# A change to a kernel

A Trainium2 kernel in raw Bass. Each change is traced through the code before it is run; then its result is given, and at the end why.

## The inputs

From the reference program:

~~~python
kernel_name = 'mk_decoder_preln_d1_seqx_r4_3bfc90'
~~~

The reference program's inputs, by name, type and shape:

~~~text
x: float32 [8, 256, 256]
ctx_1024: float32 [8, 256, 256]
L0_attn_in_proj_w: float32 [1160, 256]
L0_attn_conv_w: float32 [640, 4]
L0_attn_conv_b: float32 [640]
L0_attn_dt_bias: float32 [8]
L0_attn_A_log: float32 [8]
L0_attn_D: float32 [8]
L0_attn_ssm_norm_w: float32 [512]
L0_attn_out_proj_w: float32 [256, 512]
L0_attn_rms_w: float32 [256]
L0_attn_fc1_w: float32 [2048, 256]
L0_attn_fc2_w: float32 [256, 1024]
L0_xattn_igate_w: float32 [4, 768]
L0_xattn_igate_b: float32 [4]
L0_xattn_fgate_w: float32 [4, 768]
L0_xattn_fgate_b: float32 [4]
L0_xattn_out_w: float32 [256]
L0_ffn_w_gate: float32 [704, 256]
L0_ffn_w_up: float32 [704, 256]
L0_ffn_w_down: float32 [256, 704]
~~~

## The kernel

This version passes the check below. Parts that the changes do not touch are left out, as marked.

~~~python
from contextlib import ExitStack
import concourse.bass as bass
from concourse import mybir
F32 = mybir.dt.float32
I32 = mybir.dt.int32
BF16 = mybir.dt.bfloat16
ALU = mybir.AluOpType
ACT = mybir.ActivationFunctionType
AX = mybir.AxisListType
P = 128
B, S, D = 8, 256, 256
C = S // P
T = B * C
KD = D // P
DI = 2 * D
NH, HD, NS = 8, 64, 64
CONV = 4
NCH = (DI + 2 * NS) // P
DIN = 2 * DI + 2 * NS + NH
HM = 4 * D
KM = HM // P
XH, XD = 4, 64
FF = 704
KF = -(-FF // P)
GU_ROWS = 2 * FF // P
FFN_W = GU_ROWS * D + KD * FF
QB = 16
LN_EPS = 1e-5
GRID = 1.5 * 2.0 ** 22
SHRINK = 1.0 - 2.0 ** -22
MASKED = -1e30
LEAD = 8
COUNTS = {
    "project": ("x_in0 x_in1 ln_stats ln_mv ln_ve ln_rstd u_ready u_saved u_read uT_ps uT_ready uT_used xbc_ps "
        "xpad_ready conv_step conv_ready silu_ready xsT_ps xs_saved z_ps z_saved dt_ps dt_saved g_ps g_saved"),
    "scan": ("ramp_ready seg_ps seg_read decay_ready m_ready dtx_ready edtx_ready g01_ready y_ps dx_ready "
        "off_ready y_sum y_sum2 yg_ready ms_ready ms_mean rs_ready ygT_ps ygT_ready o_ps u2_ready ms2_ready "
        "ms2_mean rs2_ready xn_ready xnT_ps xnT_ready xu_ready"),
    "mlp": ("wq_step x_u k_in0 k_in1 fc1_ps gate_ready hid_ready fc2_ps x1_ready q_stats q_mv_ready q_ve_ready q_rstd_ready "
        "q_ready qT_ps qT_ready qT_kept gates_ps gates_saved"),
    "mlstm": ("half_ps r_in0 r_in1 in0 in1 v_in0 v_in1 arg0_ps arg1_ps w0_exp w1_exp qk_ps w_ready num_ps post h_read c_ready sq_ready v_ready "
        "v_mean v_rstd hn_ready hn_scaled x2_ready"),
    "ffn": ("f_stats f_mv_ready f_ve_ready f_rstd_ready xf_norm xq_step xT_ps xT_ready gu_ps sg_ready h_prod "
        "hq_step h_lifted x_lifted hT_ps hT_ready dn_ps y_ready y_out0 y_out1"),
}
class Shared:
    pass
def row(buf, i):
    return buf[:, bass.ds(i, 1), :].rearrange("p o c -> p (o c)")
def inner(ap, n):
    return ap.unsqueeze(len(ap.shape)).to_broadcast([*ap.shape, n])
def middle(ap, n):
    return ap.unsqueeze(1).to_broadcast([ap.shape[0], n, ap.shape[1]])
def carry(eng, m):
    eng.sem_inc(m.carried, 1)
def depth_of(stages):
    return max(lag for _, lag in stages)
def step(units, stages, s):
    for stage, lag in stages:
        if 0 <= s - lag < units:
            stage(s - lag, (s - lag) % 2)
def steady(eng, units, stages, start, end):
    loops = (end - start) // 2
    if loops:
        with eng.Fori(0, loops) as j:
            for q in range(2):
                for stage, lag in stages:
                    stage(2 * j + (start + q - lag), (start + q - lag) % 2)
    for s in range(start + 2 * loops, end):
        step(units, stages, s)
def pipeline(eng, units, stages):
    depth = depth_of(stages)
    for s in range(depth):
        step(units, stages, s)
# ... lines 75 to 91 stand in the diff
    ctx = ExitStack()
    with ctx:
        scope = [ctx]
        def sb(name, shape, dt=F32):
            return scope[-1].enter_context(nc.sbuf_tensor(name, shape, dt))
        def plain(names):
            return {n: ctx.enter_context(nc.semaphore(n)) for n in names.split()}
        def counting(names):
            made = plain(names)
            m.to_raise += made.values()
            return made
        ps = ctx.enter_context(nc.psum_tensor("ps", [P, 8, 512], F32))
        bank = [ps[:, k, :] for k in range(8)]
        m = Shared()
        m.nc, m.a, m.out, m.sb, m.plain, m.bank, m.ps = nc, a, out, sb, plain, bank, ps
        m.to_raise = []
        m.counts = {phase: counting(names) for phase, names in COUNTS.items()}
        m.carried = plain("carried")["carried"]
        m.later_in = plain("later_in")["later_in"]
        m.x_res = sb("x_res", [P, T, D])
        m.u_res = sb("u_res", [P, T, D])
        m.xnT = sb("xnT", [P, B, KD * S])
        m.w_out = sb("w_out", [P, DI // P, D])
        m.w_fc1 = sb("w_fc1", [P, KD, 2 * HM])
        m.norm_w = sb("norm_w", [P, DI // P])
        m.rms_w = sb("rms_w", [P, KD])
        m.conv_w = sb("conv_w", [P, NCH, CONV])
        m.conv_b = sb("conv_b", [P, NCH])
        m.head_c = sb("head_c", [P, 3, NH])
        m.gate_w = sb("gate_w", [P, 6, 2 * XH])
        m.gate_kv = sb("gate_kv", [P, KD, 2 * XH])
        m.gate_b = sb("gate_b", [P, 2 * XH])
        m.out_w = sb("out_w", [P, D])
        m.ident = sb("ident", [P, P])
        m.le = sb("le", [P, P])
        m.gt = sb("gt", [P, P])
        m.causal = sb("causal", [P, 3, P])
        m.ident_h = sb("ident_h", [P, P], BF16)
        m.masked_h = sb("masked_h", [P, P], BF16)
        m.minus_half = sb("minus_half", [P, 16])
        m.grid_bias = sb("grid_bias", [P, 1])
        m.minus_one = sb("minus_one", [P, P], BF16)
        def phase(*fns):
            inner_scope = ExitStack()
            with inner_scope:
                scope.append(inner_scope)
                for fn in fns:
                    if isinstance(fn, tuple):
                        phase(*fn)
                    else:
                        fn(m)
                scope.pop()
        def allot_mamba(m):
            m.zs = sb("zs", [P, T, DI])
            m.xs = sb("xs", [P, T, DI])
            m.scores = sb("scores", [P, B, 3 * P])
            m.dt_raw = sb("dt_raw", [P, T, NH])
            m.dt = sb("dt", [P, T, NH])
            m.da = sb("da", [P, T, NH])
            m.decay_to_end = sb("decay_to_end", [P, T, NH])
            m.decay_from_start = sb("decay_from_start", [P, T, NH])
        def allot_mlstm(m):
            m.w_fc2 = sb("w_fc2", [P, KM, D])
            m.w_gu = sb("w_gu", [P, KD, 2 * FF])
            m.w_dn = sb("w_dn", [P, KF, D])
            m.graw = sb("graw", [P, T, 2 * XH])
            m.a_tok = sb("a_tok", [P, C * B * XH])
            m.nm_tok = sb("nm_tok", [P, C * B * XH])
        def allot_ffn_w(m):
            m.ffn_w = sb("ffn_w", [P, FFN_W])
        phase(allot_mamba, (project,), (time_steps,), (scan,))
        if stop == "scan":
            phase(dump_u)
            return
        if stop == "mlp":
            phase(allot_mlstm, (allot_ffn_w, (mlp,), (gates,)), (dump,))
            return
        if stop == "mlstm":
            phase(allot_mlstm, (allot_ffn_w, (mlp,), (gates,)), (mixer_and_ffn,))
            return
        phase(allot_mlstm, (allot_ffn_w, (mlp,), (gates,)), (mixer_and_ffn,))
def dump(m):
    nc = m.nc
    s = m.plain("dumped")
    with nc.Block() as block:
        @block.sync
        def _(sp):
            sp.dma_start(m.out.rearrange("t p d -> p t d"), m.x_res[:]).then_inc(s["dumped"], 16)
            sp.wait_ge(s["dumped"], 16)
def dump_u(m):
    nc = m.nc
    s = m.plain("dumped added")
    with nc.Block() as block:
# ... lines 185 to 188 left out
        def _(sp):
            sp.wait_ge(s["added"], 1)
            sp.dma_start(m.out.rearrange("t p d -> p t d"), m.x_res[:]).then_inc(s["dumped"], 16)
            sp.wait_ge(s["dumped"], 16)
# ... lines 193 to 217 left out
def project(m):
# ... lines 219 to 239 left out
    with nc.Block() as block:
        @block.sync
        def _(sp):
            src = m.a["x"].rearrange("(t p) d -> p t d", p=P)
            def load_x(b, p):
                sp.wait_ge(x_in[p], LEAD + 8 * b - 8 * p)
                here = bass.ds(C * b, C)
                sp.dma_start(m.x_res[:, here, :], src[:, here, :]).then_inc(x_in[p], 16)
            pipeline(sp, B, [(load_x, 0)])
            for dst, name in m.LATER:
                sp.dma_start(dst[:], m.a[name]).then_inc(m.later_in, 16)
        @block.vector
        def _(dve):
# ... lines 253 to 271 left out
            def convolve(tiles):
                def stage(b, p):
                    dve.wait_ge(t["taps_in"], 16 * len(TAPS))
                    dve.wait_ge(s["silu_ready"], LEAD + NCH * (b - 1))
                    for tap in range(CONV):
                        for k in tiles:
# ... lines 278 to 285 left out
                            ins = dve.scalar_tensor_tensor(conv[:, p, k, :], xpad[:, p, k, tap:tap + S],
# ... lines 287 to 300 left out
            pipeline(dve, B, [(dt_rows, 3), (convolve([0, 1]), 2), (apply, 1), (convolve([2, 3]), 2), (scores, 3),
                              (convolve([4]), 2), (stats, 0)])
        @block.gpsimd
        def _(pool):
# ... lines 305 to 311 left out
            pipeline(pool, B, [(rstds, 0)])
        @block.tensor
        def _(pe):
# ... lines 315 to 362 left out
            pipeline(pe, B, [(channels, 2), (score, 3), (rows, 2), (turn_x(0), 3), (turn_u, 1), (turn_x(1), 3)])
        @block.scalar
        def _(act):
# ... lines 366 to 415 left out
            pipeline(act, B, [*both, (gate(0), 2), (gate(1), 2), (save_x(0), 3), (turned, 1), (save_x(1), 3),
                              (keep, 1)])
def time_steps(m):
    nc, sb, bank = m.nc, m.sb, m.bank
    W = T * NH
    flat = lambda t: t[:].rearrange("p t h -> p (t h)")
    neg_a = sb("neg_a", [P, NH])
    work = [sb(f"sp{k}", [P, W]) for k in range(4)]
    s = m.plain("ts_dve ts_act ts_pe")
    with nc.Block() as block:
        @block.vector
        def _(dve):
# ... lines 428 to 431 left out
            dve.tensor_tensor(m.da[:], m.dt[:], middle(neg_a[:], T), ALU.mult).then_inc(s["ts_dve"], 1)
# ... lines 433 to 446 left out
def softplus_steps(dve, done, exp_done, out, x, work, sign, before=0):
    absx, e, s2, acc = (w[:] for w in work)
    n = 0
    def step(ins):
        nonlocal n
        n += 1
        ins.then_inc(done, 1)
        dve.wait_ge(done, before + n)
    step(dve.scalar_tensor_tensor(absx, x, -1.0, x, ALU.mult, ALU.max))
    dve.wait_ge(exp_done, 1)
    step(dve.tensor_scalar(s2, e, 2.0, None, ALU.add))
    step(dve.reciprocal(acc, s2))
    step(dve.tensor_tensor(e, e, acc, ALU.mult))
    step(dve.tensor_tensor(s2, e, e, ALU.mult))
    TERMS = 8
    step(dve.tensor_scalar(acc, s2, 1.0 / (2 * TERMS + 1), None, ALU.mult))
    for k in range(TERMS - 1, 0, -1):
        step(dve.scalar_tensor_tensor(acc, acc, 1.0 / (2 * k + 1), s2, ALU.add, ALU.mult))
    step(dve.scalar_tensor_tensor(acc, acc, 1.0, e, ALU.add, ALU.mult))
    step(dve.tensor_scalar(absx, x, sign, 0.0, ALU.mult, ALU.max))
    step(dve.scalar_tensor_tensor(out, acc, 2.0, absx, ALU.mult, ALU.add))
    if sign < 0:
        step(dve.tensor_scalar(out, out, -1.0, None, ALU.mult))
    return n
def scan(m):
# ... lines 472 to 489 left out
    with nc.Block() as block:
        @block.gpsimd
        def _(pool):
# ... lines 493 to 520 left out
            pipeline(pool, B, [(ramps, 0), (skips, 1), (norm_gate, 2), (norm_sum, 4)])
        @block.tensor
        def _(pe):
# ... lines 524 to 570 left out
            pipeline(pe, B, [
# ... lines 572 to 575 left out
        def _(act):
# ... lines 577 to 616 left out
            pipeline(act, B, [
# ... lines 618 to 621 left out
        def _(dve):
# ... lines 623 to 666 left out
            pipeline(dve, B, [
# ... lines 668 to 672 left out
class Quantiser:
# ... lines 674 to 684 left out
    def step(self, k, unit, x):
        dve, done = self.dve, self.done
        away = self.lifted is not None
        blocks = lambda t: t.rearrange("p (n q) -> p n q", q=QB)
        v, g, amax, scale, inv = self.v[:], self.g[:], self.amax[:], self.scale[:], self.inv[:]
        base = LEAD + (self.STEPS_AWAY if away else self.STEPS) * unit
        if away and k == 5:
            return
        if k > 0 and not (away and k == 6):
            dve.wait_ge(done, base + (k if k <= 5 or not away else k - 1))
        if k == 0:
            dve.tensor_reduce(amax, blocks(x), AX.X, ALU.max, apply_absolute_value=True).then_inc(done, 1)
        elif k == 1:
            dve.tensor_scalar(scale, amax, 1.0 / 6.0, 1e-12, ALU.mult, ALU.max).then_inc(done, 1)
        elif k == 2:
            dve.reciprocal(inv, scale).then_inc(done, 1)
        elif k == 3:
            dve.scalar_tensor_tensor(blocks(v), inner(inv, QB), SHRINK, blocks(x), ALU.mult, ALU.mult).then_inc(done, 1)
        elif k == 4:
            dve.tensor_scalar(g.bitcast(I32), v.bitcast(I32), 0x7F800000, None, ALU.bitwise_and).then_inc(done, 1)
        elif k == 5:
            dve.tensor_scalar(g, g, 1.0, GRID, ALU.max, ALU.mult).then_inc(done, 1)
        elif k == 6:
            if away:
                dve.wait_ge(self.lifted, LEAD + unit + 1)
            dve.scalar_tensor_tensor(v, g, self.lift, v, ALU.add, ALU.add).then_inc(done, 1)
        elif k == 7:
            dve.scalar_tensor_tensor(v, g, self.lift, v, ALU.add, ALU.subtract).then_inc(done, 1)
        else:
            dve.scalar_tensor_tensor(blocks(x), blocks(v), -1.0, inner(scale, QB), ALU.mult, ALU.mult).then_inc(done, 1)
def mlp(m):
# ... lines 716 to 728 left out
    UNIT = FFN_W // B
    wq = Quantiser(nc.vector, s["wq_step"], "wq", sb, UNIT)
    k_in = (s["k_in0"], s["k_in1"])
    with nc.Block() as block:
        @block.sync
        def _(sp):
            sp.dma_start(m.w_fc2[:], m.a["w_fc2"]).then_inc(t["fc2_in"], 16)
            def load_k(b, p):
                sp.wait_ge(s["gates_ps"], LEAD + b - 1)
                sp.dma_start(kT[:, p, :, :], m.a["ctxT"][:, :, bass.ds(b * S, S)]).then_inc(k_in[p], 16)
            pipeline(sp, B, [(load_k, 0)])
        @block.tensor
        def _(pe):
# ... lines 742 to 780 left out
            pipeline(pe, B, [
# ... lines 782 to 784 left out
        def _(act):
# ... lines 786 to 796 left out
            pipeline(act, B, [
# ... lines 798 to 800 left out
        def _(pool):
# ... lines 802 to 811 left out
            pipeline(pool, B, [(add_mamba, 0), (rstds, 1)])
        @block.vector
        def _(dve):
# ... lines 815 to 850 left out
            def weights(first, end):
                def stage(b, p):
# ... lines 853 to 855 left out
                    for k in range(first, end):
                        wq.step(k, b, m.ffn_w[:, bass.ds(b * UNIT, UNIT)])
# ... lines 858 to 860 left out
            pipeline(dve, B, [
                (pair(0), 0), (weights(0, 3), 1), (pair(1), 0), (weights(3, 5), 1), (pair(2), 0), (weights(5, 7), 1),
                (pair(3), 0), (weights(7, 9), 1), (residual, 1), (gate_rows, 2), (norm, 1)])
def gates(m):
    nc, sb, bank = m.nc, m.sb, m.bank
    ROWS = B * XH
# ... lines 867 to 889 left out
    with nc.Block() as block:
# ... lines 891 to 894 left out
        def _(dve):
# ... lines 896 to 902 left out
            def step(ins):
                nonlocal n
                n += 1
                ins.then_inc(s["gt_dve"], 1)
                dve.wait_ge(s["gt_dve"], n)
            dve.wait_ge(s["gt_pe"], 1)
            dve.tensor_copy(igT[:], bank[0][0:ROWS, 0:S])
            step(dve.tensor_copy(lfT[:], bank[1][0:ROWS, 0:S]))
            dve.wait_ge(s["gt_ones"], 1)
            step(dve.tensor_tensor_scan(cs[:], ones[:], lfT[:], 0.0, ALU.mult, ALU.add))
            step(dve.scalar_tensor_tensor(aT[:], cs[:], -1.0, lfT[:], ALU.mult, ALU.add))
            step(dve.tensor_tensor(aT[:], aT[:], igT[:], ALU.add))
            step(dve.tensor_tensor_scan(R[:], aT[:], aT[:], -3e38, ALU.max, ALU.max))
            step(dve.tensor_tensor(nm[:], cs[:], R[:], ALU.add))
            m.nm_at = n
            step(dve.tensor_copy(parts[:, 0, :], R[:]))
            step(dve.tensor_tensor(rest[:, 0, :], R[:], parts[:, 0, :], ALU.subtract))
            step(dve.tensor_copy(parts[:, 1, :], rest[:, 0, :]))
            step(dve.tensor_tensor(rest[:, 1, :], rest[:, 0, :], parts[:, 1, :], ALU.subtract))
            step(dve.tensor_copy(parts[:, 2, :], rest[:, 1, :]))
            m.parts_at = n
            dve.tensor_scalar(m.out_w[:], m.out_w[:], 1.0, None, ALU.add)
            dve.wait_ge(s["gt_pe"], 2)
            dve.tensor_copy(m.a_tok[:], bank[2][:, 0:C * ROWS])
            dve.tensor_scalar(m.nm_tok[:], bank[3][:, 0:C * ROWS], 1e-8, None, ALU.add)
        @block.scalar
        def _(act):
            act.wait_ge(s["gt_dve"], 2)
            act.activation(work[1][:], work[0][:], ACT.Exp, scale=-1.0).then_inc(s["gt_act"], 1)
            def save(n):
                dst = groups[n][1]
                act.wait_ge(s["w_turned"], n + 1)
                act.activation(dst, bank[4 + n % 4][0:dst.shape[0], 0:dst.shape[1]], ACT.Copy).then_inc(s["w_saved"], 1)
            for n in range(BETWEEN):
                save(n)
            act.wait_ge(s["gt_dve"], m.nm_at)
            act.activation(nm[:], nm[:], ACT.Exp, scale=-1.0).then_inc(s["gt_act"], 1)
            for n in range(BETWEEN, len(groups)):
                save(n)
        @block.sync
        def _(sp):
            sp.wait_ge(s["gt_dve"], m.parts_at)
            sp.dma_start(m.rows_dram, parts[:]).then_inc(s["gt_row"], 16)
            sp.wait_ge(s["gt_row"], 16)
        @block.tensor
        def _(pe):
            pe.wait_ge(s["gt_dve"], m.lf_at)
            for c in range(C):
                pe.transpose(bank[0][0:ROWS, c * P:(c + 1) * P], ig[:, c, :], m.ident[:])
                last = pe.transpose(bank[1][0:ROWS, c * P:(c + 1) * P], lf[:, c * ROWS:(c + 1) * ROWS], m.ident[:])
            last.then_inc(s["gt_pe"], 1)
            def turn(n):
                if n >= 4:
                    pe.wait_ge(s["w_saved"], n - 3)
                for k, src in enumerate(groups[n][0]):
                    last = pe.transpose(bank[4 + n % 4][0:src.shape[1], k * P:(k + 1) * P], src, m.ident[:])
                last.then_inc(s["w_turned"], 1)
            for n in range(BETWEEN):
                turn(n)
            pe.wait_ge(s["gt_act"], 2)
            for c in range(C):
                pe.transpose(bank[2][:, c * ROWS:(c + 1) * ROWS], aT[:, c * P:(c + 1) * P], m.ident[0:ROWS, 0:ROWS])
                last = pe.transpose(bank[3][:, c * ROWS:(c + 1) * ROWS], nm[:, c * P:(c + 1) * P],
                                    m.ident[0:ROWS, 0:ROWS])
            last.then_inc(s["gt_pe"], 1)
            for n in range(BETWEEN, len(groups)):
                turn(n)
def mixer_and_ffn(m):
    nc, sb, bank, ps = m.nc, m.sb, m.bank, m.ps
    rmax = sb("rmax", [P, 2, XH * S], BF16)
    v = sb("v", [P, 2, C, XH * (XD + 1)])
    kT = sb("kT2", [P, 2, KD, S])
    qT = sb("qT2", [P, 2, KD, S])
    w0 = sb("w0", [P, 2, XH, S])
    w1 = sb("w1", [P, 2, XH, P])
    den = sb("den", [P, 2, C * XH])
    h = sb("h", [P, 2, C * XH, XD])
    sq = sb("sq", [P, C * XH, XD])
    mu = sb("h_mean", [P, C * XH])
    var = sb("var", [P, 2, C * XH])
    rv = sb("rv", [P, 2, C * XH])
# ... lines 984 to 990 stand in the diff
        return ap.rearrange("p (c h) -> p c h", c=C)
    HALF = FF // 2
    st = sb("f_st", [P, 2, 6])
    mv = sb("f_mv", [P, 2, 2])
    ve = sb("f_ve", [P, 2, 1])
    rstd = sb("f_rstd", [P, 2, 1])
    xf = sb("xf", [P, 2, D])
    xT = sb("xT", [P, 2, KD * P])
    sg = sb("sg", [P, FF])
    hf = sb("hf", [P, 2, FF])
    hT = sb("hT", [P, 2, KF, P])
    y = sb("y", [P, 2, D])
    f = m.counts["ffn"]
    y_out = (f["y_out0"], f["y_out1"])
    xq = Quantiser(nc.vector, f["xq_step"], "xq", sb, D, f["x_lifted"])
    hq = Quantiser(nc.vector, f["hq_step"], "hq", sb, FF, f["h_lifted"])
    with nc.Block() as block:
        @block.sync
        def _(sp):
            def load_r(b, p):
                sp.wait_ge(s["arg1_ps"], LEAD + b - 1)
                carry(sp, m)
                sp.dma_start(rmax[0:3, p, :].rearrange("j (h t) -> j h t", h=XH),
                             m.rows_dram[bass.ds(b * XH, XH), :, :].rearrange("h j t -> j h t")).then_inc(r_in[p], 16)
            def load_qk(b, p):
                sp.wait_ge(s["qk_ps"], LEAD + C * (b - 1))
                carry(sp, m)
                sp.dma_start(kT[:, p, :, :], m.a["ctxT"][:, :, bass.ds(b * S, S)]).then_inc(arrived[p], 16)
                sp.dma_start(qT[:, p, :, :].rearrange("p k t -> p (k t)"), row(m.xnT, b)).then_inc(arrived[p], 16)
            def load_v(b, p):
                sp.wait_ge(s["num_ps"], LEAD + b - 1)
                carry(sp, m)
                for c in range(C):
                    sp.dma_start(v[:, p, c, :].rearrange("p (h e) -> p h e", h=XH)[:, :, 0:XD],
                                 m.a["ctx"][bass.ds((C * b + c) * P, P), :].rearrange("p (h e) -> p h e", h=XH))\
                      .then_inc(v_in[p], 16)
            sp.wait_ge(t["ones_set"], 1)
            def store(t, p):
                sp.wait_ge(f["y_ready"], LEAD + t + 1)
# ... lines 1030 to 1037 stand in the diff
        def _(pe):
            def args(b, p):
                pe.wait_ge(r_in[p], LEAD + 8 * b + (16 - 8 * p))
                pe.wait_ge(s["w0_exp"], LEAD + b)
                r = rmax[:, p, :].rearrange("j (k par t) -> j par k t", par=2, k=2)
                for par in range(2):
                    pe.matmul(bank[par][:].rearrange("p (k t) -> p k t", k=2), m.minus_one[:], r[:, par], start=True,
                              stop=False, skip_group_check=True)
                    last = pe.matmul(bank[par][:].rearrange("p (k t) -> p k t", k=2)[:, :, 0:P], m.ident_h[:],
                                     middle(m.masked_h[:], 2), start=False, stop=True, skip_group_check=True)
                last.then_inc(s["arg0_ps"], 1)
                pe.wait_ge(s["w1_exp"], LEAD + b)
                for par in range(2):
                    pe.matmul(bank[2][:, par * S:(par + 1) * S].rearrange("p (k t) -> p k t", k=2), m.minus_one[:],
                              r[:, par, :, P:S], start=(par == 0), stop=False, skip_group_check=True)
                pe.matmul(bank[2][:].rearrange("p (h t) -> p h t", h=XH), m.ident_h[:], middle(m.masked_h[:], XH),
                          start=False, stop=True, skip_group_check=True).then_inc(s["arg1_ps"], 1)
            def scores(b, p, c, par):
                width = S - c * P
                lanes = slice(XD * par, XD * par + XD)
                to = bank[3 + par] if c == 0 else bank[5][:, par * S:]
                for k in range(KD):
                    last = pe.matmul(to[:, k * width:(k + 1) * width], kT[lanes, p, k, c * P:(c + 1) * P],
                                     qT[lanes, p, k, c * P:S], start=True, stop=True)
                return last
            def scores0(b, p):
                pe.wait_ge(s["w_ready"], LEAD + C * (b - 1) + 1)
                pe.wait_ge(arrived[p], LEAD + 2 * (8 * b + (16 - 8 * p)))
                scores(b, p, 0, 0)
                scores(b, p, 0, 1).then_inc(s["qk_ps"], 1)
            def scores1_even(b, p):
                pe.wait_ge(s["w_ready"], LEAD + C * b)
                scores(b, p, 1, 0).then_inc(s["half_ps"], 1)
            def scores1_odd(b, p):
                pe.wait_ge(s["half_ps"], LEAD + b + 1)
                scores(b, p, 1, 1).then_inc(s["qk_ps"], 1)
            def sums(b, p):
                pe.wait_ge(s["w_ready"], LEAD + C * (b + 1))
                pe.wait_ge(s["h_read"], LEAD + b)
                pe.wait_ge(v_in[p], LEAD + C * (8 * b + (16 - 8 * p)))
                for hd in range(XH):
                    i = 2 * (hd % 2) + hd // 2
                    cols = slice(hd * (XD + 1), (hd + 1) * (XD + 1))
                    pe.matmul(bank[6][:, cols], w0[:, p, i, 0:P], v[:, p, 0, cols], start=True, stop=True)
                    pe.matmul(bank[7][:, cols], w0[:, p, i, P:S], v[:, p, 0, cols], start=True, stop=False)
                    last = pe.matmul(bank[7][:, cols], w1[:, p, i, :], v[:, p, 1, cols], start=False,
                                     stop=True)
                last.then_inc(s["num_ps"], 1)
            def turn_x(t, p):
                pe.wait_ge(f["xq_step"], LEAD + Quantiser.STEPS_AWAY * (t + 1))
                pe.wait_ge(f["xT_ready"], LEAD + t)
                pe.wait_ge(s["w0_exp"], LEAD + B)
                for k in range(KD):
                    last = pe.transpose(bank[0][:, k * P:(k + 1) * P], xf[:, p, k * P:(k + 1) * P], m.ident[:])
                last.then_inc(f["xT_ps"], 1)
            def gate_up(t, p):
                pe.wait_ge(f["xT_ready"], LEAD + t + 1)
                pe.wait_ge(f["h_prod"], LEAD + t)
                pe.wait_ge(s["w1_exp"], LEAD + B)
                pe.wait_ge(s["w_ready"], LEAD + C * B)
                for j in range(4):
                    for k in range(KD):
                        last = pe.matmul(bank[1 + j][:, 0:HALF], xT[:, p, k * P:(k + 1) * P],
                                         m.w_gu[:, k, j * HALF:(j + 1) * HALF], start=(k == 0), stop=(k == KD - 1))
                last.then_inc(f["gu_ps"], 1)
            def turn_h(t, p):
                pe.wait_ge(f["hq_step"], LEAD + Quantiser.STEPS_AWAY * (t + 1))
                pe.wait_ge(f["hT_ready"], LEAD + t)
                pe.wait_ge(s["h_read"], LEAD + B)
                for k in range(KF):
                    w = min(P, FF - k * P)
                    last = pe.transpose(bank[5 + k // 4][0:w, (k % 4) * P:(k % 4 + 1) * P],
                                        hf[:, p, k * P:k * P + w], m.ident[:])
                last.then_inc(f["hT_ps"], 1)
            def down(t, p):
                pe.wait_ge(f["hT_ready"], LEAD + t + 1)
                pe.wait_ge(f["y_ready"], LEAD + t)
                for k in range(KF):
                    w = min(P, FF - k * P)
                    last = pe.matmul(bank[7][:, 0:D], hT[0:w, p, k, :], m.w_dn[0:w, k, :], start=(k == 0),
                                     stop=(k == KF - 1))
# ... lines 1119 to 1125 stand in the diff
                for c, (w, src_ps, done) in enumerate(((w0, s["arg0_ps"], s["w0_exp"]), (w1, s["arg1_ps"], s["w1_exp"]))):
                    act.wait_ge(s["num_ps"], LEAD + b - 1)
                    act.wait_ge(src_ps, LEAD + b + 1)
                    carry(act, m)
                    width = S - c * P
                    for i in range(XH):
                        par, k = i // 2, i % 2
                        src = bank[par][:, k * S:(k + 1) * S] if c == 0 else bank[2][:, i * P:(i + 1) * P]
                        at = c * B * XH + 2 * k + par
                        last = act.activation(w[:, p, i, :], src, ACT.Exp,
                                              bias=m.a_tok[:, bass.ds(b * XH + at, 1)])
                    last.then_inc(done, 1)
            def squares(b, p):
                act.wait_ge(s["c_ready"], LEAD + b + 1)
                act.wait_ge(s["v_ready"], LEAD + b)
                act.activation(sq[:].rearrange("p g e -> p (g e)"), h[:, p, :, :].rearrange("p g e -> p (g e)"),
                               ACT.Square).then_inc(s["sq_ready"], 1)
            def turned_h(t, p):
                act.wait_ge(f["hT_ps"], LEAD + t + 1)
                act.wait_ge(f["dn_ps"], LEAD + t - 1)
                flat = hT[:, p, :, :].rearrange("p k t -> p (k t)")
                w = FF - (KF - 1) * P
                act.activation(flat[:, 0:4 * P], bank[5][:], ACT.Copy)
                act.activation(flat[:, 4 * P:5 * P], bank[6][:, 0:P], ACT.Copy)
                act.activation(flat[0:w, 5 * P:6 * P], bank[6][0:w, P:2 * P], ACT.Copy).then_inc(f["hT_ready"], 1)
            def silu(t, p):
                act.wait_ge(f["gu_ps"], LEAD + t + 1)
                act.wait_ge(f["h_prod"], LEAD + t)
                act.activation(sg[:].rearrange("p (j n) -> p j n", j=2), ps[:, 1:3, 0:HALF], ACT.Silu)\
                   .then_inc(f["sg_ready"], 1)
            def turned_x(t, p):
                act.wait_ge(f["xT_ps"], LEAD + t + 1)
                act.wait_ge(f["gu_ps"], LEAD + t - 1)
                act.activation(xT[:, p, :], bank[0][:, 0:KD * P], ACT.Copy).then_inc(f["xT_ready"], 1)
            def lift_h(t, p):
                act.wait_ge(f["hq_step"], LEAD + Quantiser.STEPS_AWAY * t + 5)
                act.activation(hq.g[:], hq.g[:], ACT.Relu, bias=m.grid_bias[:], scale=GRID).then_inc(f["h_lifted"], 1)
            def lift_x(t, p):
                act.wait_ge(f["xq_step"], LEAD + Quantiser.STEPS_AWAY * t + 5)
# ... lines 1165 to 1171 stand in the diff
                n = C * b + c
                w, done = ((w0, s["w0_exp"]), (w1, s["w1_exp"]))[c]
                dve.wait_ge(s["qk_ps"], LEAD + n + 1)
                dve.wait_ge(done, LEAD + b + 1)
                for k in range(2 if c == 0 else 1):
                    mine = (w[:, p, 2 * k:2 * k + 2, :] if c == 0 else w[:, p, :, :]).rearrange("p k t -> p (k t)")
                    last = dve.scalar_tensor_tensor(mine, bank[3 + k if c == 0 else 5][:], XD ** -0.5, mine, ALU.mult,
                                                    ALU.mult)
                last.then_inc(s["w_ready"], 1)
            def normalise(b, p):
                sums = ps[:, 6:8, 0:XH * (XD + 1)].rearrange("p c (h e) -> p c h e", e=XD + 1)
                d = both(den[:, p, :])
                dve.wait_ge(s["num_ps"], LEAD + b + 1)
                dve.wait_ge(s["x2_ready"], LEAD + C * (b - 1))
                STEPS = 5
                base = LEAD + STEPS * b
                dve.tensor_scalar(d, sums[:, :, :, XD], -1.0, None, ALU.mult).then_inc(s["post"], 1)
                dve.wait_ge(s["post"], base + 1)
                dve.tensor_tensor(d, sums[:, :, :, XD], d, ALU.max).then_inc(s["post"], 1)
                dve.wait_ge(s["post"], base + 2)
                nm = m.nm_tok[:].rearrange("p (c r) -> p c r", c=C)[:, :, bass.ds(b * XH, XH)]
                dve.scalar_tensor_tensor(d, d, 1e-8, nm, ALU.add, ALU.max).then_inc(s["post"], 1)
                dve.wait_ge(s["post"], base + 3)
                dve.reciprocal(den[:, p, :], den[:, p, :]).then_inc(s["post"], 1)
                dve.wait_ge(s["post"], base + 4)
                hp = h[:, p, :, :]
                for c in range(C):
                    last = dve.tensor_tensor(hp[:, c * XH:(c + 1) * XH, :], sums[:, c, :, 0:XD],
                                             inner(den[:, p, c * XH:(c + 1) * XH], XD), ALU.mult)
                last.then_inc(s["h_read"], 1)
                dve.wait_ge(s["h_read"], LEAD + b + 1)
                dve.tensor_reduce(mu[:], hp, AX.X, ALU.add).then_inc(s["post"], 1)
                dve.wait_ge(s["post"], base + 5)
                dve.scalar_tensor_tensor(hp, inner(mu[:], XD), -1.0 / XD, hp, ALU.mult, ALU.add).then_inc(s["c_ready"], 1)
            def variance(b, p):
                dve.wait_ge(s["sq_ready"], LEAD + b + 1)
                dve.wait_ge(s["v_rstd"], LEAD + b - 1)
                dve.tensor_reduce(var[:, p, :], sq[:], AX.X, ALU.add).then_inc(s["v_ready"], 1)
            def scale(b, p):
                dve.wait_ge(s["v_rstd"], LEAD + b + 1)
                hp = h[:, p, :, :]
                dve.tensor_tensor(hp, hp, inner(rv[:, p, :], XD), ALU.mult).then_inc(s["hn_ready"], 1)
            def tile_stats(t, p):
                dve.wait_ge(s["x2_ready"], LEAD + t + C - p)
                carry(dve, m)
                dve.bn_stats(st[:, p, :], row(m.x_res, t)).then_inc(f["f_stats"], 1)
                dve.wait_ge(f["f_stats"], LEAD + t + 1)
                carry(dve, m)
                dve.bn_aggr(mv[:, p, :], st[:, p, :]).then_inc(f["f_mv_ready"], 1)
            def norm(t, p):
                dve.wait_ge(f["f_rstd_ready"], LEAD + t + 1)
                dve.wait_ge(f["xT_ps"], LEAD + t - 1)
                dve.tensor_scalar(xf[:, p, :], row(m.x_res, t), mv[:, p, 0:1], rstd[:, p, :], ALU.subtract, ALU.mult)\
                   .then_inc(f["xf_norm"], 1)
            def product(t, p):
                dve.wait_ge(f["sg_ready"], LEAD + t + 1)
                dve.wait_ge(f["hT_ps"], LEAD + t - 1)
                dve.tensor_tensor(hf[:, p, :].rearrange("p (j n) -> p j n", j=2), ps[:, 3:5, 0:HALF],
                                  sg[:].rearrange("p (j n) -> p j n", j=2), ALU.mult).then_inc(f["h_prod"], 1)
            def step_x(k):
                def stage(t, p):
                    if k == 0:
                        dve.wait_ge(f["xf_norm"], LEAD + t + 1)
                        dve.wait_ge(f["xq_step"], LEAD + Quantiser.STEPS_AWAY * t)
                    xq.step(k, t, xf[:, p, :])
                return stage
            def step_h(k):
                def stage(t, p):
                    if k == 0:
                        dve.wait_ge(f["h_prod"], LEAD + t + 1)
                        dve.wait_ge(f["hq_step"], LEAD + Quantiser.STEPS_AWAY * t)
                    hq.step(k, t, hf[:, p, :])
                return stage
            def output(t, p):
                dve.wait_ge(f["dn_ps"], LEAD + t + 1)
                dve.wait_ge(y_out[p], LEAD + 8 * t - 8 * p)
                dve.tensor_tensor(y[:, p, :], row(m.x_res, t), bank[7][:, 0:D], ALU.add).then_inc(f["y_ready"], 1)
            first = [stage for k in range(5) for stage in ((step_h(k), 3), (step_x(k), 1))]
# ... lines 1250 to 1256 stand in the diff
                pool.wait_ge(s["v_ready"], LEAD + b + 1)
                pool.wait_ge(s["hn_ready"], LEAD + b - 1)
                carry(pool, m)
                pool.tensor_scalar(var[:, p, :], var[:, p, :], 1.0 / XD, LN_EPS, ALU.mult, ALU.add).then_inc(s["v_mean"], 1)
                pool.wait_ge(s["v_mean"], LEAD + b + 1)
                pool.tensor_tensor(rv[:, p, :], var[:, p, :], m.minus_half[:, 0:C * XH], ALU.pow).then_inc(s["v_rstd"], 1)
            def residual(b, p):
                pool.wait_ge(s["hn_ready"], LEAD + b + 1)
                rows = h[:, p, :, :].rearrange("p (c h) e -> p c (h e)", c=C)
                pool.tensor_tensor(rows, rows, middle(m.out_w[:], C), ALU.mult).then_inc(s["hn_scaled"], 1)
                pool.wait_ge(s["hn_scaled"], LEAD + b + 1)
                here = m.x_res[:, bass.ds(C * b, C), :]
                pool.tensor_tensor(here, here, rows, ALU.add).then_inc(s["x2_ready"], C)
            pool.memset(rmax[:], 0.0)
            pool.memset(v[:], 1.0).then_inc(t["ones_set"], 1)
            def tile_rstd(t, p):
                pool.wait_ge(f["f_mv_ready"], LEAD + t + 1)
                carry(pool, m)
                pool.tensor_scalar(ve[:, p, :], mv[:, p, 1:2], LN_EPS, None, ALU.add).then_inc(f["f_ve_ready"], 1)
                pool.wait_ge(f["f_ve_ready"], LEAD + t + 1)
# ... lines 1277 to 1283 stand in the diff
    from concourse.bass_utils import run_bass_kernel_spmd
    x = {k: np.asarray(v) for k, v in inputs.items()}
    def columns(w):
        n, k = w.shape
        kt = -(-k // P)
        full = np.zeros((kt * P, n), w.dtype)
        full[:k] = w.T
        return full.reshape(kt, P, n).transpose(1, 0, 2)
    def tiles(v):
        return v.reshape(-1, P, *v.shape[1:]).swapaxes(0, 1)
    def spread(v):
        return np.broadcast_to(v, (P, *v.shape))
    ctx = x["ctx_1024"].reshape(T * P, D)
    arrays = {
        "x": x["x"].reshape(T * P, D),
        "ctx": ctx,
        "ctxT": columns(ctx),
        "w_in": columns(x["L0_attn_in_proj_w"]),
        "conv_w": tiles(x["L0_attn_conv_w"]),
        "conv_b": tiles(x["L0_attn_conv_b"]),
        "head_c": spread(np.stack([x["L0_attn_dt_bias"], x["L0_attn_A_log"], x["L0_attn_D"]])),
        "norm_w": tiles(x["L0_attn_ssm_norm_w"]),
        "rms_w": tiles(x["L0_attn_rms_w"]),
        "w_out": columns(x["L0_attn_out_proj_w"]),
        "w_fc1": columns(x["L0_attn_fc1_w"]),
        "w_fc2": columns(x["L0_attn_fc2_w"]),
        "gate_w": columns(np.concatenate([x["L0_xattn_igate_w"], x["L0_xattn_fgate_w"]])),
        "gate_b": spread(np.concatenate([x["L0_xattn_igate_b"], x["L0_xattn_fgate_b"]])),
        "out_w": spread(x["L0_xattn_out_w"]),
        "ffn_w": np.concatenate([tiles(np.concatenate([x["L0_ffn_w_gate"], x["L0_ffn_w_up"]])).reshape(P, -1),
                                 tiles(x["L0_ffn_w_down"]).reshape(P, -1)], axis=1),
    }
    arrays = {f"in_{k}": np.ascontiguousarray(v) for k, v in arrays.items()}
    nc = bacc.Bacc("TRN2", target_bir_lowering=False, num_devices=1)
    aps = {k[3:]: nc.dram_tensor(k, v.shape, mybir.dt.from_np(v.dtype), kind="ExternalInput").ap()
           for k, v in arrays.items()}
    out = nc.dram_tensor("out", (T, P, D), F32, kind="ExternalOutput").ap()
    build(nc, aps, out, STOP)
    r = run_bass_kernel_spmd(nc, [arrays], core_ids=[0])
    return r.results[0]["out"].reshape(B, S, D)
STOP = None
~~~

## The check

Each version is built for the chip and then run in the instruction-level simulator with its race detector on. The run must end, and the outputs must be finite and agree with the reference within bounds. A version can fail by a data race, a semaphore race, a deadlock, NaN or inf, wrong values, a read of memory that it has not written, or a refusal by the build. The simulator fills memory that was never written with NaN and refuses most reads of bytes that still belong to an earlier tile.

## Change 1, to the kernel above

~~~diff
--- before.py
+++ after.py
@@ -75,17 +75,15 @@
     steady(eng, units, stages, depth, units)
     for s in range(units, units + depth):
         step(units, stages, s)
-def pipelines(eng, units, stages, next_units, next_stages, overlap):
-    depth = depth_of(stages) if stages else 0
+def pipelines(eng, units, stages, next_units, next_stages, early, overlap):
+    depth = depth_of(stages)
     for s in range(depth):
         step(units, stages, s)
-    if stages:
-        steady(eng, units, stages, depth, units)
+    steady(eng, units, stages, depth, units - early)
     for s in range(overlap):
-        step(units, stages, units + s)
+        step(units, stages, units - early + s)
         step(next_units, next_stages, s)
-    if next_stages:
-        steady(eng, next_units, next_stages, overlap, next_units)
+    steady(eng, next_units, next_stages, overlap, next_units)
     for s in range(next_units, next_units + overlap):
         step(next_units, next_stages, s)
 def build(nc, a, out, stop=None):
@@ -984,7 +982,7 @@
     s = m.counts["mlstm"]
     arrived = (s["in0"], s["in1"])
     r_in = (s["r_in0"], s["r_in1"])
-    OVERLAP = 5
+    EARLY, OVERLAP = 2, 5
     v_in = (s["v_in0"], s["v_in1"])
     t = m.plain("ones_set")
     def both(ap):
@@ -1030,8 +1028,8 @@
                 sp.dma_start(m.out[bass.ds(t, 1), :, :].rearrange("o p d -> (o p) d"), y[:, p, :])\
                   .then_inc(y_out[p], 16)
             mixer = [(load_r, 0), (load_qk, 0), (load_v, 0)]
-            forward = [(store, 0)]
-            pipelines(sp, B, mixer, T, forward, OVERLAP)
+            forward = [(store, 5)]
+            pipelines(sp, B, mixer, T, forward, EARLY, OVERLAP)
             for each in y_out:
                 sp.wait_ge(each, LEAD + 16 * (T // 2))
         @block.tensor
@@ -1119,7 +1117,7 @@
                 last.then_inc(f["dn_ps"], 1)
             mixer = [(args, 0), (scores0, 0), (scores1_even, 0), (sums, 1), (scores1_odd, 0)]
             forward = [(turn_h, 4), (gate_up, 2), (down, 4), (turn_x, 1)]
-            pipelines(pe, B, mixer, T, forward, OVERLAP)
+            pipelines(pe, B, mixer, T, forward, EARLY, OVERLAP)
         @block.scalar
         def _(act):
             def exps(b, p):
@@ -1165,7 +1163,7 @@
                 act.activation(xq.g[:], xq.g[:], ACT.Relu, bias=m.grid_bias[:], scale=GRID).then_inc(f["x_lifted"], 1)
             mixer = [(exps, 0), (squares, 1)]
             forward = [(turned_h, 4), (lift_h, 3), (lift_x, 1), (silu, 2), (turned_x, 1)]
-            pipelines(act, B, mixer, T, forward, OVERLAP)
+            pipelines(act, B, mixer, T, forward, EARLY, OVERLAP)
         @block.vector
         def _(dve):
             def weights(b, p, c):
@@ -1250,7 +1248,7 @@
             last = [stage for k in range(6, 9) for stage in ((step_h(k), 3), (step_x(k), 1))]
             mixer = [(lambda b, p: weights(b, p, 0), 0), (variance, 2), (normalise, 1), (lambda b, p: weights(b, p, 1), 0), (scale, 2)]
             forward = [(product, 3), (norm, 1), *first, (output, 5), (tile_stats, 0), *last]
-            pipelines(dve, B, mixer, T, forward, OVERLAP)
+            pipelines(dve, B, mixer, T, forward, EARLY, OVERLAP)
         @block.gpsimd
         def _(pool):
             def rstds(b, p):
@@ -1277,7 +1275,7 @@
                 pool.tensor_tensor(rstd[:, p, :], ve[:, p, :], m.minus_half[:, 0:1], ALU.pow).then_inc(f["f_rstd_ready"], 1)
             mixer = [(rstds, 2), (residual, 2)]
             forward = [(tile_rstd, 0)]
-            pipelines(pool, B, mixer, T, forward, OVERLAP)
+            pipelines(pool, B, mixer, T, forward, EARLY, OVERLAP)
 def kernel(**inputs):
     import numpy as np
     import concourse.bacc as bacc
~~~

### Trace

**Step 1. The hunks.**
- `pipelines`: gains `early`, drops the guards for empty stage lists, ends the first `steady` at `units - early`, and runs overlap steps from `units - early + s`.
- Constants: `EARLY, OVERLAP = 2, 5`.
- sync: `store` lag 0 becomes 5 (`y`, `m.out`, `y_ready`, `y_out`).
- tensor: new call only; banks 0 to 7 of both halves now mix differently.
- scalar: new call; `sq`, `w0`, `w1`, `xT`, `hT`, `sg`.
- vector: new call; `h`, `den`, `x_res`, `xf`, `hf`.
- gpsimd: new call; `var`, `rv`, `x_res`, `ve`, `rstd`.

**Step 2. Does each unit still run exactly once?** B = 8, T = 16. The first `steady` now ends at 6 and the overlap covers mixer steps 6 to 10. The largest mixer lag is 2, so the last unit is at step 9, inside the range; step 10 is empty. On tensor, `steady(1, 6)` makes 2 loops (steps 1 to 4) and then step 5 alone; on vector, `steady(2, 6)` makes 2 loops exactly. The parity argument `(start + q - lag) % 2` keeps matching the unit, because j adds 2. The forward half runs steps 0 to 4 in the overlap, `steady(5, 16)` covers 5 to 14 in loops plus 15, and the tail covers 16 to 20. The largest forward lag is 5, so unit 15 ends at step 20. All units are covered.

**Step 3. Do the removed guards matter?** All five printed calls pass non-empty `mixer` and `forward`, and each has the new seven arguments. The other phases' printed calls are `pipeline(`, whose signature is unchanged.

**Step 4. Does the sync queue block?** Could `store(0)` stand before `load_r(6)` or `load_r(7)` and wait for `y_ready`, which needs the mixer's end? With lag 5, `step(next_units, next_stages, s)` for s = 0 to 4 gives s - 5 < 0, so nothing is issued. Loads 6 and 7 come at overlap s = 0 and 1. Stores 0 to 10 come in steps 5 to 15 and 11 to 15 in the tail. Each `y_out` receives 8 increments of 16, matching `LEAD + 16 * (T // 2)`. The line `forward = [(store, 5)]` closes it.

**Step 5. Overlap s = 0 (mixer step 6).** Vector: `weights(6,0)`, `variance(4)`, `normalise(5)`, `weights(6,1)`, `scale(4)`, then `tile_stats(0)`. The latter waits `x2_ready >= LEAD + t + C - p` = LEAD + 2, that is `residual(0)`, which ran at gpsimd step 2. For t = 1, p = 1 it is also LEAD + 2; for t = 2, LEAD + 4. So the threshold names batch t // 2 exactly and does not rely on the whole mixer being finished. Gpsimd: `rstds(4)`, `residual(4)`, `tile_rstd(0)`, which waits for the vector's `f_mv_ready` of the same s. No cycle there.

**Step 6. Overlap s = 1 (mixer step 7), the tightest one.**
Tensor: `args(7)` needs `w0_exp` LEAD + 7 (`exps(6)`); `scores0(7)` needs `w_ready` LEAD + 13 (`weights(6,0)`); `scores1_even(7)` needs LEAD + 14; `sums(6)` needs `h_read` LEAD + 6, given by `normalise(5)` at s = 0; `scores1_odd(7)`. Then `turn_x(0)` needs `xq_step` of tile 0 and `w0_exp` LEAD + 8.
Scalar: `exps(7)` needs `num_ps` LEAD + 6 (`sums(5)`) and the arguments; `squares(6)` needs `c_ready` LEAD + 7; then `lift_x(0)`, `turned_x(0)`.
Vector: `weights(7,0)`, `variance(5)`, `normalise(6)` (`num_ps` LEAD + 7, `x2_ready` LEAD + 10 from `residual(4)`), `weights(7,1)`, `scale(5)`, then `norm(0)` and the quantiser of tile 0, whose step 6 waits for `lift_x(0)`.
Is there a loop? The vector's `normalise(6)` needs only `sums(6)`, issued before `turn_x(0)`. The scalar's `squares(6)` needs only that `normalise`, before the vector's quantiser. `turn_x(0)` waits for the quantiser, which waits for `lift_x(0)`, which waits for quantiser step 4. `turned_x(0)` follows. It drains. On gpsimd, `rstds(5)` and `residual(5)` need `variance(5)` and `scale(5)`, and `scale(5)` needs only `rstds(5)`.

**Step 7. Overlap s = 2 and 3.** At s = 2 tensor runs `sums(7)` (`h_read` LEAD + 7 from `normalise(6)`), then `gate_up(0)` and `turn_x(1)`. `gate_up(0)` needs `xT_ready` LEAD + 1 (scalar, s = 1), `w1_exp` LEAD + 8 and `w_ready` LEAD + 16 (`weights(7,1)`, s = 1). Vector: `variance(6)`, `normalise(7)` needing `sums(7)` and `residual(5)`, `scale(6)`, then tile 1's quantiser. Scalar: `squares(7)`, `lift_x(1)`, `silu(0)`, `turned_x(1)`; `squares(7)` needs `normalise(7)` and `v_ready` LEAD + 7 from `variance(6)`, both ahead of the quantiser. At s = 3 the vector does `variance(7)` and `scale(7)`, gpsimd does `rstds(7)` and `residual(7)`, and `product(0)` waits for `silu(0)`. At s = 4 `turn_h(0)` needs `h_read` LEAD + 8, raised at s = 2. From s = 4 on no mixer unit remains.

**Step 8. PSUM banks, now that both halves are live together.** The PSUM page of the Trainium skill warns that two engines on one bank and quadrant collide and that no arbitration happens.
- Bank 0: `turn_x` waits `w0_exp` LEAD + B, after the last `exps` read.
- Banks 1 and 2: `gate_up` waits `w1_exp` LEAD + B; the preceding `w0_exp` wait on the same queue covers bank 1.
- Banks 3 and 4: `w_ready` LEAD + C * B, after the last `weights` read.
- Bank 5: `turn_h` comes after `gate_up` on the tensor queue, so that wait has passed.
- Banks 6 and 7: `turn_h` waits `h_read` LEAD + B; the increment is on the last read in `normalise(7)`, and `down` follows `turn_h`.

Does a later mixer write fall on a bank the forward half owns? After `turn_x(0)` the only mixer matmul left is `sums(7)`, on banks 6 and 7, before `turn_h(0)`. Accumulation bits are therefore safe as well: every forward group uses `start` in its own bank.

**Step 9. SBUF sharing.** `x_res` is the one buffer both halves touch: `residual(b)` writes rows 2b and 2b + 1, while `bn_stats`, `norm` and `output` read row t. While `tile_stats(0)` to `tile_stats(4)` run, `residual(4)` to `residual(7)` may be active, on rows 8 to 15; the rows read are 0 to 4. Tile 8 reads at step 8 and waits LEAD + 10, `residual(4)`. `norm` and `output` follow that wait on the vector queue. The quantisers, `xf`, `hf`, `st`, `mv` and `y` belong to the forward half alone; `h`, `var`, `rv` and `sq` to the mixer alone.

**Step 10. Semaphore counts and neighbours.** In this Block each count that is waited for is raised by one engine or by one DMA slot: `x2_ready` by gpsimd only, `h_read` by vector only. `y_out[p]` gets one store at a time, since `output` waits `LEAD + 8 * t - 8 * p` before reusing the slot: t = 2 asks LEAD + 16. New vector neighbours, such as `scale(5)` before `norm(0)`, share no data. Inside the forward half, stage order is unchanged, so its own waits keep their meaning.

**Step 11. Weighing.** No fault follows from the printed lines. The riskiest new access is `bn_stats` on `x_res` while `residual` still writes later rows, closed by `dve.wait_ge(s["x2_ready"], LEAD + t + C - p)`; next is `turn_x(0)` in bank 0, closed by `pe.wait_ge(s["w0_exp"], LEAD + B)`. The residual doubt is a blocking order across queues, which the walk of s = 0 to 3 did not find. The forecast is that the version passes.

Verdict before the run: it passes the check (chance of passing: 94 in 100).

### Result

The version passed the check.

## Why change 1 passed

A near version deadlocked:

~~~text
DeadlockException: Deadlock detected!
simulate(): machine quiescent with 5 timeline(s) still parked — deadlock:
  Core 0: PE waits for SP, SP waits for DVE, DVE waits for PE.
  The program has branches, so an instruction said to be still to come may never run.
  Core 0: PE is stuck at I-4875 (EventSemaphore, just before kernel.py:1042): r_in1 (Sem174) is 56 and must be >= 72. SP I-4589 (DMACopy, kernel.py:1011) would add 16, but comes 2 instructions after I-4586, where SP is stuck.
[cut]
~~~

From that version to this one:

~~~diff
--- before.py
+++ after.py
@@ -1029,5 +1029,5 @@
                   .then_inc(y_out[p], 16)
             mixer = [(load_r, 0), (load_qk, 0), (load_v, 0)]
-            forward = [(store, 0)]
+            forward = [(store, 5)]
             pipelines(sp, B, mixer, T, forward, EARLY, OVERLAP)
             for each in y_out:
~~~

The easiest break was on the sync queue, which issues in order. With `EARLY` = 2, loads 6 and 7 move into the overlap, as `step(units, stages, units - early + s)` for s = 0 and 1, each followed by a forward step. `forward = [(store, 5)]` keeps every store out of s = 0 to 4, so both loads go out first.

The near version has `(store, 0)`. After loads 6, `store(0)` waits for `y_ready` at `LEAD + 1`, raised by `output(0)`, five forward steps later on the vector queue. The message fits: `r_in1` stands at 56 = 8 + 3·16 (loads 1, 3, 5), and `args(7, 1)` wants 8 + 56 + 8 = 72. The missing DMACopy, likely `load_r(7)`, lies behind the wait where SP is stuck, likely `store(0)`. DVE waits for PE, likely in `weights(7, 0)`, ahead of `output(0)`. The message names the engines, not the last two stages.

In the first kernel `(store, 0)` was safe because `steady(eng, units, stages, depth, units)` issued all eight loads before any store. The rule, from the code and the message: an in-order queue must not hold a wait ahead of an issue which that wait depends on.

On a chip. No chip run of this version is shown, and a pass in the simulator leaves that open.

The trace in hindsight. Step 4 decided it: it asked whether `store(0)` stands before loads 6 and 7 and closed that with the lag of 5.

False:
- Step 6, "needs only `sums(6)`": `normalise(6)` also waits `x2_ready` LEAD + 10, from `residual(4)`, as the step itself said earlier.
- Step 6, "needs only that `normalise`": `squares(6)` also waits `v_ready` LEAD + 6, from `variance(5)`.
- Step 9, "`x_res` is the one buffer both halves touch": `m.minus_half` is read by both; neither half writes it.

None opens a cycle or a race. The pass settles, in the simulator, the doubt about blocking across queues in s = 0 to 3. No deciding step rested on left-out lines.

To carry over. When a change interleaves the end of one pipeline with the start of the next, check on each in-order queue, DMA-issuing ones included, that no wait of the second stands ahead of an issue of the first on which that wait depends.
